# Bidirectional selective-scan layer with soft expert routing, experts and merge

A Trainium2 kernel in raw Bass, and a series of changes to it. Each change is traced through the code, then its result is given.

The sequence stage loops over `B` sequences, and each loop body runs 128 scan tiles. Per tile the scalar engine writes a decay into `e_ps` and a tanh into `f_ps`, the pool engine forms `g_ring`, the vector engine runs `scan`, `guard` and, on even tiles, `times_c`, and the tensor engine sums `v_ring` into `y_ps`. Around the tiles, 72 side slots for projections, convolutions, normalisation and routing share the two `side` banks at the tiles given by `slot_tiles`, and their follow-up steps run a fixed number of tiles (the lag) later. Semaphore counts, several of them offset by `CR`, order the engines and protect the rings and banks. Expert and merge stages then process the routed slots from DRAM.

## The inputs

The reference program's inputs, by name, type and shape:

~~~text
L0_attn_x: float32 [16, 512, 256]
L0_attn_in_proj_w: float32 [1024, 256]
L0_attn_conv_w: float32 [512, 1, 4]
L0_attn_conv_b: float32 [512]
L0_attn_x_proj_w: float32 [48, 512]
L0_attn_dt_proj_w: float32 [512, 16]
L0_attn_dt_proj_b: float32 [512]
L0_attn_A_log: float32 [512, 16]
L0_attn_D: float32 [512]
L0_attn_out_proj_w: float32 [256, 512]
L0_attn_conv_b_w: float32 [512, 1, 4]
L0_attn_conv_b_b: float32 [512]
L0_attn_x_proj_b_w: float32 [48, 512]
L0_attn_dt_proj_b_w: float32 [512, 16]
L0_attn_dt_proj_b_b: float32 [512]
L0_attn_A_b_log: float32 [512, 16]
L0_attn_D_b: float32 [512]
L0_ffn_norm_g: float32 [256]
L0_ffn_norm_b: float32 [256]
L0_ffn_slot_g: float32 [256]
L0_ffn_slot_b: float32 [256]
L0_ffn_scale: float32 [1]
L0_ffn_slot_embeds: float32 [16, 64, 256]
L0_ffn_Wg: float32 [16, 256, 512]
L0_ffn_bg: float32 [16, 512]
L0_ffn_Wu: float32 [16, 256, 512]
L0_ffn_bu: float32 [16, 512]
L0_ffn_Wd: float32 [16, 512, 256]
L0_ffn_bd: float32 [16, 256]
~~~

## The kernel

This version passes the check below. Parts that the changes do not touch are left out, as marked.

~~~python
from contextlib import ExitStack
import math
import concourse.bass as bass
from concourse import mybir
F32 = mybir.dt.float32
I32 = mybir.dt.int32
ALU = mybir.AluOpType
ACT = mybir.ActivationFunctionType
AX_X = mybir.AxisListType.X
P = 128
LN_EPS = 1e-5
SCAN_EPS = 1e-12
HALF_NEG_LN_EPS = -0.5 * math.log(SCAN_EPS)
def halves(t):
    return t.rearrange("p a b -> p (a b)")
def make_identity(eng, ident, done):
    eng.memset(ident[:], 0.0).then_inc(done, 1)
    eng.wait_ge(done, 1)
    eng.affine_select(out=ident[:], in_=ident[:], compare_op=ALU.not_equal, fill=1.0, base=0,
                      pattern=[[-1, P]], channel_multiplier=1).then_inc(done, 1)
NORM_STEPS = 2 + 3 + 3 * 3 + 1
def norm_step(dve, k, link, src, dst, stats, mv, rstd, tmp, done):
    rows = src.shape[1]
    var = mv[:, :, 1]
    if k == 0:
        for t in range(rows):
            ins = dve.bn_stats(stats[:, t], src[:, t])
        link(ins)
    elif k == 1:
        dve.memset(tmp[:], 0.0)
        for t in range(rows):
            ins = dve.bn_aggr(mv[:, t], stats[:, t])
        link(ins)
    elif k == 2:
        link(dve.tensor_scalar(var, var, LN_EPS, None, ALU.add))
    elif k == 3:
        link(dve.tensor_scalar(tmp[:].bitcast(I32), var.bitcast(I32), 1, None, ALU.arith_shift_right))
    elif k == 4:
        link(dve.tensor_scalar(rstd[:].bitcast(I32), tmp[:].bitcast(I32), -1.0, float(0x5F3759DF), ALU.mult, ALU.add))
    elif k < NORM_STEPS - 1:
        if (k - 5) % 3 == 0:
            link(dve.scalar_tensor_tensor(out=tmp[:], in0=rstd[:], scalar=-0.5, in1=rstd[:], op0=ALU.mult, op1=ALU.mult))
        elif (k - 5) % 3 == 1:
            link(dve.tensor_tensor(tmp[:], tmp[:], var, ALU.mult))
        else:
            link(dve.scalar_tensor_tensor(out=rstd[:], in0=tmp[:], scalar=1.5, in1=rstd[:], op0=ALU.add, op1=ALU.mult))
    else:
        for t in range(rows):
            ins = dve.tensor_scalar(dst[:, t], src[:, t], mv[:, t, 0:1], rstd[:, t:t + 1], ALU.subtract, ALU.mult)
        ins.then_inc(done, 1)
NORM_LINKS = NORM_STEPS - 1
def norm_steps(dve, link, src, dst, stats, mv, rstd, tmp, done):
    for k in range(NORM_STEPS):
        norm_step(dve, k, link, src, dst, stats, mv, rstd, tmp, done)
def timetable():
    order = """
        res0 conv1_0 out0 out1 out2 out3 conv1_1 res1 conv1_2 res2 conv1_3 res3 x1_0 dt1_0 dt1_1 xnT0 xnT1
        rows0 rows1 dt1_2 cols0 cols1 rowsT0 rowsT1 dt1_3 colsT0 colsT1 slots0 slots1
        rows2 rows3 cols2 cols3 rowsT2 rowsT3 colsT2 in0_0 colsT3 in0_1 slots2 in0_2 slots3 in0_3 conv0_0
        rows4 conv0_1 rows5 conv0_2 cols4 cols5 conv0_3 rowsT4 rowsT5 x0_0 colsT4 colsT5 slots4 slots5 dt0_0
        rows6 rows7 dt0_1 cols6 cols7 dt0_2 dt0_3 rowsT6 rowsT7 colsT6 colsT7 slots6 slots7"""
    return [(name[:-1].rstrip("_"), int(name[-1])) for name in order.split()]
WEIGHT = {"out": 2.0, "res": 3.4, "conv0": 5.2, "conv1": 5.2, "x0": 4.4, "x1": 4.4, "dt0": 5.0, "dt1": 5.0, "in0": 2.2,
          "xnT": 0.8, "rows": 3.3, "cols": 3.4, "rowsT": 1.0, "colsT": 1.0, "slots": 2.2}
IN_TILE = 64
def slot_tiles(table, last, seg):
    tiles, first_in = [], table.index(("in0", 0))
    for slots, begin, end in ((table[:first_in], 0, IN_TILE), (table[first_in:], IN_TILE, last)):
        turns = [t for t in range(begin, end) if t % seg >= 3]
        total, before = sum(WEIGHT[kind] for kind, _ in slots), 0.0
        for kind, _ in slots:
            tile = turns[int(before / total * len(turns))]
            tiles.append(max([tile] + tiles[-1:] + [t + 2 for t in tiles[-2:-1]]))
            before += WEIGHT[kind]
    return tiles
PROLOGUE = ("in0", "conv0", "x0", "dt0")
EPILOGUE = ("out", "xnT", "rows", "cols", "rowsT", "colsT", "slots")
def sequence_stage(nc, xT, x, in_wT, conv_w, conv_b, x_wT, dt_wT, dt_b, A_log, D, out_wT,
                   slot_e, slot_g, slot_b, scale, norm_g, norm_b, bc_scr, x1_scr, pT_scr, rinv_scr, sT_scr):
    B, L, DM = x.shape
    DI = in_wT.shape[1] // 2
    NDIR, R, _ = dt_wT.shape
    N = A_log.shape[-1]
    KC = conv_w.shape[-1]
    KM, KI, LT = DM // P, DI // P, L // P
    S = slot_e.shape[0]
    E = sT_scr.shape[0]
    SE = S // E
    ST = S // P
    HS = 512
    PAD = KC - 1
    PAIRS = KI // 2
    SEG = 2 * N
    TILES = NDIR * PAIRS * SEG
    assert L == 512 and KI == 4 and KM == 2 and LT == 4 and S == 2 * HS and N == 16
    TABLE = timetable()
    SLOTS = len(TABLE)
    PRO = [s for s, (k, _) in enumerate(TABLE) if k in PROLOGUE]
    EPI = [s for s, (k, _) in enumerate(TABLE) if k in EPILOGUE]
    tile_of = slot_tiles(TABLE, TILES - 6, SEG)
    SKIPS = {10: ((0, 0, 0),), 14: ((0, 1, 0),), 26: ((1, 0, 0),), 29: ((1, 1, 0),),
             38: ((0, 0, 1),), 42: ((0, 1, 1),), 50: ((1, 0, 1),), 54: ((1, 1, 1),)}
    NORM_TILE = 14
    CR = 256
    VR = 6
    RING = [i % 3 for i in range(TILES // 2)]
    RING[-1] = 1
    def slots_at(t, kinds):
        return [s for s in range(SLOTS) if tile_of[s] == t and TABLE[s][0] in kinds]
    def chunk_of(t):
        return (t // SEG) % PAIRS * 2 + t % 2
    def dir_of(t):
        return t // (PAIRS * SEG)
    def state_of(t):
        return t % SEG // 2
    with ExitStack() as ctx:
        def sb(name, shape):
            return ctx.enter_context(nc.sbuf_tensor(name, shape, F32))
        def sem(name):
            return ctx.enter_context(nc.semaphore(name))
        y_ps = ctx.enter_context(nc.psum_tensor("y_ps", [P, 2, 512], F32))
        e_ps = ctx.enter_context(nc.psum_tensor("e_ps", [P, 2, 512], F32))
        f_ps = ctx.enter_context(nc.psum_tensor("f_ps", [P, 2, 512], F32))
        side = ctx.enter_context(nc.psum_tensor("side", [P, 2, 512], F32))
        w_in = sb("w_in", [P, KM, 2 * DI])
        w_conv = sb("w_conv", [P, NDIR, KI, KC])
        b_conv_half = sb("b_conv_half", [P, NDIR, KI])
        w_x = sb("w_x", [P, NDIR, KI, R + 2 * N])
        w_dt = sb("w_dt", [R, NDIR, DI])
        b_dt = sb("b_dt", [P, NDIR, KI])
        d_skip = sb("d_skip", [P, NDIR, KI])
        w_out = sb("w_out", [P, KI, DM])
        a_neg = sb("a_neg", [P, NDIR, KI, N])
        a_neg_half = sb("a_neg_half", [P, NDIR, KI, N])
        guard_bias = sb("guard_bias", [P, 1])
        one = sb("one", [P, 1])
        ident = sb("ident", [P, P])
        conv_diag = sb("conv_diag", [P, NDIR, KI, KC, P])
# ... lines 139 to 152 left out
        x1 = sb("x1", [P, LT, DM])
        xn = sb("xn", [P, LT, DM])
        xnT = sb("xnT", [P, KM, L])
        stats, mv = sb("stats", [P, LT, 6]), sb("mv", [P, LT, 2])
        rstd, tmp = sb("rstd", [P, LT]), sb("tmp", [P, LT])
        se = dt[0][:].rearrange("p a (b c) -> p (a b) c", c=DM)
        sg_bc, sb_bc = xn[:, 0], xn[:, 1]
        row_max, row_sum, row_inv = sb("row_max", [P, LT]), sb("row_sum", [P, LT]), sb("row_inv", [P, LT])
        col_max, col_sum, col_inv = sb("col_max", [P, ST]), sb("col_sum", [P, ST]), sb("col_inv", [P, ST])
        b_ring, c_ring = sb("b_ring", [P, 3, L]), sb("c_ring", [P, 3, L])
        g_ring = sb("g_ring", [P, 4, L])
        s_ring = sb("s_ring", [P, 3, L])
        z_ring = sb("z_ring", [P, 3, L])
        v_ring = sb("v_ring", [P, VR, L])
        row_t = sb("row_t", [P, S])
        se_stats = row_t[:, 0:6 * ST].rearrange("p (a b) -> p a b", b=6)
        se_mv = row_t[:, 6 * ST:8 * ST].rearrange("p (a b) -> p a b", b=2)
        se_rstd, se_tmp = row_t[:, 8 * ST:9 * ST], row_t[:, 9 * ST:10 * ST]
        scale_bc = row_t[:, 10 * ST:10 * ST + 1]
        rowT_ring = sb("rowT_ring", [P, 2, L])
        disp_ring = sb("disp_ring", [P, 2, L])
        dispT_ring = sb("dispT_ring", [P, 2, L])
        sT_ring = sb("sT_ring", [P, 2, KM, P])
        w_loaded, ident_done, init_done, const_done, a_exp_done = (
            sem(n) for n in ("w_loaded", "ident_done", "init_done", "const_done", "a_exp_done"))
        sp_steps = sem("sp_steps")
        se_normed, se_done, seT_ps, seT_done = sem("se_normed"), sem("se_done"), sem("seT_ps"), sem("seT_done")
        xT_loaded, x_loaded, bc_stored = sem("xT_loaded"), sem("x_loaded"), sem("bc_stored")
        side_done = sem("side_done")
        side_free = [sem(f"side_free{q}") for q in range(2)]
        u0_done, u1_done, gate_done = sem("u0_done"), sem("u1_done"), sem("gate_done")
        exp_done, one_done, fix_done, ln_done = sem("exp_done"), sem("one_done"), sem("fix_done"), sem("ln_done")
        max_done, dt_done, rsum_done, dtu_done = sem("max_done"), sem("dt_done"), sem("rsum_done"), sem("dtu_done")
        f_ready, g_done, scan_done, z_done = sem("f_ready"), sem("g_done"), sem("scan_done"), sem("z_done")
        v_even, v_odd, v_used = sem("v_even"), sem("v_odd"), sem("v_used")
        y_evac, yg_done = sem("y_evac"), sem("yg_done")
        chain, x1_done, xn_normed = (
            sem(n) for n in ("chain", "x1_done", "xn_normed"))
        rmax_done, prob_done, rinv_done = sem("rmax_done"), sem("prob_done"), sem("rinv_done")
        cmax_done, cinv_done, disp_done = sem("cmax_done"), sem("cinv_done"), sem("disp_done")
        x1_stored, rinv_stored = sem("x1_stored"), sem("rinv_stored")
        u_done = (u0_done, u1_done)
        b_loaded = [sem(f"b_loaded{k}") for k in range(3)]
        c_loaded = [sem(f"c_loaded{k}") for k in range(3)]
        rowT_stored = [sem(f"rowT_stored{k}") for k in range(2)]
        sT_stored = [sem(f"sT_stored{k}") for k in range(2)]
        NW = 15
        class At:
            def __init__(self, mode, b, eng):
                self.mode, self.b = mode, b
                if mode == "loop":
                    self.slot0 = eng.snap(b * SLOTS + len(PRO))
                    self.half0 = eng.snap(b * (SLOTS // 2))
                    self.ahead = eng.snap(b + 1)
            def done(self, s):
                if self.mode == "loop":
                    return self.slot0 + (s + 1)
                return PRO.index(s) + 1 if self.mode == "pro" else len(PRO) + B * SLOTS + EPI.index(s) + 1
            def bank(self, s):
                return (len(PRO) + s) % 2 if self.mode == "loop" else (self.done(s) - 1) % 2
            def freed(self, s, more=1):
                if self.mode == "loop":
                    return self.half0 + ((len(PRO) + s) // 2 + more + CR)
                return (self.done(s) - 1) // 2 + more + CR
            def seq(self, d):
                if self.mode == "loop":
                    return self.ahead if d == 0 else self.b
                return 0 if self.mode == "pro" else B
        block = ctx.enter_context(nc.Block())
        @block.sync
        def _(sp):
            sp.dma_start(w_in[:], in_wT.rearrange("(k p) n -> p k n", p=P)).then_inc(w_loaded, 16)
            sp.dma_start(w_out[:], out_wT.rearrange("(k p) n -> p k n", p=P)).then_inc(w_loaded, 16)
            sp.dma_start(w_dt[:], dt_wT.rearrange("d r n -> r d n")).then_inc(w_loaded, 16)
            for dst, src in ((w_conv, conv_w), (b_conv_half, conv_b), (w_x, x_wT), (b_dt, dt_b), (d_skip, D), (a_neg, A_log)):
# ... lines 228 to 235 left out
            def go():
                sp.sem_inc(sp_steps, 1)
            def store_bc(at, d):
                s = TABLE.index(("x0", 0) if d == 0 else ("x1", 0))
                row = bass.ds(at.seq(d), 1) if at.mode == "loop" else slice(0, 1)
                sp.wait_ge(side_free[at.bank(s)], at.freed(s))
                go()
                sp.dma_start(bc_scr[row, d].rearrange("o m l -> (o m) l"), xdbl[R:R + 2 * N]).then_inc(bc_stored, 16)
            def load(at, i, c):
                d, n = i // (PAIRS * N), i % N
                ring, loaded = ((b_ring, b_loaded), (c_ring, c_loaded))[c]
                last = max(j for j in range(i - TILES // 2, i) if RING[j % (TILES // 2)] == RING[i])
                if c == 0:
                    sp.wait_ge(g_done, at.b * TILES + (2 * last + 2 + CR))
                else:
                    sp.wait_ge(v_even, at.b * (TILES // 2) + (last + 1 + CR))
                    sp.wait_ge(v_odd, at.b * (TILES // 2) + (last + 1 + CR))
                if i % (PAIRS * N) == 0 and c == 0:
                    sp.wait_ge(bc_stored, (at.b * 2 + (d + 1)) * 16)
# ... lines 255 to 257 left out
            def store_rowT(at, i):
                row = bass.ds(at.seq(1), 1)
                s = TABLE.index(("rowsT", i))
                sp.wait_ge(side_free[at.bank(s)], at.freed(s))
                t, half = i // 2, i % 2
                dst = pT_scr[row, :, half * 4:half * 4 + 4, t * P:(t + 1) * P].rearrange("o p c l -> (o p) c l")
                go()
                sp.dma_start(dst, rowT_ring[:, i % 2].rearrange("p (c l) -> p c l", c=4)).then_inc(rowT_stored[i % 2], 16)
            def store_sT(at, i):
                s = TABLE.index(("slots", i))
                sp.wait_ge(side_free[at.bank(s)], at.freed(s))
                go()
                for k in range(KM):
                    dst = sT_scr[i * (P // SE):(i + 1) * (P // SE), k].rearrange("e p (b s) -> b p e s", s=SE)
                    dst = dst[bass.ds(at.seq(1), 1)].rearrange("o p e s -> (o p) e s")
                    sp.dma_start(dst, sT_ring[:, i % 2, k].rearrange("p (e s) -> p e s", s=SE)).then_inc(sT_stored[i % 2], 16)
            def store_x1(at):
                sp.wait_ge(x1_done, at.seq(1) + (1 + CR))
                go()
                sp.dma_start(x1_scr[bass.ds(at.seq(1), 1)].rearrange("o (t p) d -> p (o t) d", p=P), x1[:]).then_inc(x1_stored, 16)
            def store_rinv(at):
                sp.wait_ge(rinv_done, at.seq(1) + (1 + CR))
                go()
                sp.dma_start(rinv_scr[bass.ds(at.seq(1), 1)].rearrange("o p t -> (o p) t"), row_inv[:]).then_inc(rinv_stored, 16)
# ... lines 282 to 287 left out
            def side_stores(at, t):
                for s in slots_at(t, ("x0", "x1", "rowsT", "slots", "xnT")):
                    kind, i = TABLE[s]
                    if kind == "x0":
                        store_bc(at, 0)
# ... lines 293 to 300 left out
            def steps(at, load_next_x):
                load(at, 0, 0)
                for i in range(TILES // 2):
                    if i + 1 < TILES // 2:
                        load(at, i + 1, 0)
                    load(at, i, 1)
# ... lines 307 to 314 left out
                    if i == 28:
                        sp.wait_ge(gate_done, (at.b + 1) * KI)
                        go()
                        load_next_x()
                for t in range(TILES - 10, TILES):
                    side_stores(at, t)
                store_rinv(at)
# ... lines 322 to 327 left out
            with sp.Fori(B, B + 1, 1) as b:
                at = At("epi", b, sp)
                at.seq = lambda d: b
                for s in EPI:
                    kind, i = TABLE[s]
                    if kind == "xnT" and i == 0:
                        store_x1(at)
# ... lines 335 to 346 left out
        def _(pool):
# ... lines 348 to 350 left out
            def dtu_of_pair(at, s, chunks):
                kind, c = TABLE[s]
                d = int(kind[-1])
                pool.wait_ge(dt_done, at.seq(d) * 4 + (d * PAIRS + c // 2 + 1))
                for q in chunks:
                    pool.tensor_tensor(dtu[d][:, q], dt[d][:, q], u[d][:, q, PAD:], ALU.mult).then_inc(dtu_done, 1)
            pro = At("pro", None, pool)
            for s in PRO:
                if TABLE[s] in (("dt0", 1), ("dt0", 3)):
                    dtu_of_pair(pro, s, (TABLE[s][1] - 1, TABLE[s][1]))
            with pool.Fori(0, B, 1) as b:
                at = At("loop", b, pool)
                t0 = pool.snap(b * TILES)
                t0_half = pool.snap(b * (TILES // 2))
                def inputs(t):
                    d, c, i = dir_of(t), chunk_of(t), t // 2
                    if t % (TILES // NDIR) == 0:
                        pool.wait_ge(dtu_done, b * 8 + (d + 1) * KI)
                    k = RING[i]
                    loaded = (b_loaded if t % 2 == 0 else c_loaded)[k]
                    pool.wait_ge(loaded, b * (RING.count(k) * 16) + (RING[:i].count(k) + 1) * 16)
                    pool.wait_ge(scan_done, t0 + (t - 3 + CR))
                    pool.tensor_tensor(g_ring[:, t % 4], dtu[d][:, c], b_ring[:, k], ALU.mult).then_inc(g_done, 1)
                inputs(0)
                inputs(1)
                for t in range(TILES):
                    if t + 2 < TILES:
                        inputs(t + 2)
                    if t % 2 == 1:
# ... lines 380 to 382 left out
                    for lag in (8, 9):
                        for s in slots_at(t - lag, ("dt0", "dt1")):
                            if TABLE[s][1] % 2 == 1:
                                dtu_of_pair(at, s, (TABLE[s][1] - 9 + lag,))
        @block.scalar
        def _(act):
# ... lines 389 to 395 left out
            def side_step(at, s, lag):
                kind, i = TABLE[s]
                src, free = side[:, at.bank(s)], side_free[at.bank(s)]
                d = int(kind[-1]) if kind[-1] in "01" else None
                if lag == 2 and kind not in ("out", "cols"):
                    act.wait_ge(side_done, at.done(s))
# ... lines 402 to 410 left out
                    elif kind in ("x0", "x1"):
# ... lines 412 to 414 left out
                        c_rows = src[R + N:R + 2 * N]
                        act.activation(xdbl[R + N:R + 2 * N], c_rows if d == 0 else c_rows[:, ::-1], ACT.Copy,
                                       scale=0.5).then_inc(free, 1)
                    elif kind in ("dt0", "dt1"):
# ... lines 419 to 452 left out
                if kind == "cols" and lag == 3:
                    act.wait_ge(cmax_done, at.seq(1) * ST + (i + 1))
                    act.activation(disp_ring[:, i % 2], src, ACT.Exp, bias=col_max[:, i:i + 1],
                                   accum_out=col_sum[:, i:i + 1]).then_inc(free, 1)
# ... lines 457 to 460 left out
            with act.Fori(0, B, 1) as b:
                at = At("loop", b, act)
                t0 = act.snap(b * TILES)
                t0_half = act.snap(b * (TILES // 2))
                seq4 = act.snap(b * 4)
                def decay(t):
                    d, c, n = dir_of(t), chunk_of(t), state_of(t)
                    if t % (TILES // NDIR) == 0:
                        act.wait_ge(dt_done, seq4 + (d + 1) * PAIRS)
                    act.wait_ge(scan_done, t0 + (t - 1 + CR))
                    act.activation(e_ps[:, t % 2], dt[d][:, c], ACT.Exp, scale=a_neg[:, d, c, n:n + 1])
                decay(0)
                for t in range(TILES):
                    d, c, n = dir_of(t), chunk_of(t), state_of(t)
                    if t + 1 < TILES:
                        decay(t + 1)
                    if t % (TILES // NDIR) == 0:
                        act.wait_ge(rsum_done, b * 8 + (d + 1) * KI)
                    if t % 2 == 0:
                        act.wait_ge(v_even, t0_half + (t // 2 + CR))
                    else:
                        act.wait_ge(z_done, t0 + (t - 1 + CR))
                    act.activation(f_ps[:, t % 2], rsum[d][:, c], ACT.Tanh,
                                   scale=a_neg_half[:, d, c, n:n + 1], bias=guard_bias[:]).then_inc(f_ready, 1)
                    for s in range(SLOTS):
                        side_step(at, s, t - tile_of[s])
            epi = At("epi", None, act)
            for s in EPI:
# ... lines 489 to 491 left out
        def _(dve):
# ... lines 493 to 506 left out
            def link(ins):
                links[0] += 1
                ins.then_inc(chain, 1)
                dve.wait_ge(chain, links[0])
# ... lines 511 to 531 left out
            def side_step(at, s, lag):
                kind, i = TABLE[s]
                src, free = side[:, at.bank(s)], side_free[at.bank(s)]
                if kind == "out" and lag == 2:
# ... lines 536 to 548 left out
                if kind in ("dt0", "dt1"):
# ... lines 550 to 569 left out
                    if lag in (8, 9) and i % 2 == 1:
                        dve.wait_ge(dt_done, pairs)
                        c = i - 9 + lag
                        rsum_c, dt_c = rsum[d][:, c], dt[d][:, c]
                        dve.memset(rsum_c[:, L - 1:L] if d == 0 else rsum_c[:, 0:1], 0.0)
                        out, data = (rsum_c[:, 0:L - 1], dt_c[:, 1:L]) if d == 0 else (rsum_c[:, 1:L], dt_c[:, 0:L - 1])
                        if d == 0:
                            out, data = out[:, ::-1], data[:, ::-1]
# ... lines 578 to 588 left out
                if kind == "cols":
                    if lag == 2:
                        dve.wait_ge(side_done, at.done(s))
                        dve.tensor_reduce(col_max[:, i:i + 1], src, AX_X, ALU.max, negate=True).then_inc(cmax_done, 1)
                    if lag == 4:
                        dve.wait_ge(free, at.freed(s))
                        dve.reciprocal(col_inv[:, i:i + 1], col_sum[:, i:i + 1]).then_inc(cinv_done, 1)
                    if lag == 5:
                        dve.wait_ge(cinv_done, at.seq(1) * ST + (i + 1))
                        dve.tensor_scalar(disp_ring[:, i % 2], disp_ring[:, i % 2], col_inv[:, i:i + 1], None,
                                          ALU.mult).then_inc(disp_done, 1)
            def norm_part(at, k):
                before = at.seq(1) * (2 * NORM_LINKS) + LINKS0
                if k == 0:
                    s = TABLE.index(("out", LT - 1))
                    dve.wait_ge(side_free[at.bank(s)], at.freed(s))
                elif k == NORM_STEPS:
                    dve.wait_ge(x1_done, at.seq(1) + (1 + CR))
                else:
                    dve.wait_ge(chain, before + (k if k < NORM_STEPS else k - 1))
                norm_step(dve, k % NORM_STEPS, lambda ins: ins.then_inc(chain, 1),
                          x1, x1 if k < NORM_STEPS else xn, stats, mv, rstd, tmp, x1_done if k < NORM_STEPS else xn_normed)
            def y_out(at, part):
                pair = slice(0, 2) if part in (1, 3) else slice(2, 4)
                if part in (1, 2):
                    dve.tensor_copy(yg[:, pair], y_ps[:]).then_inc(y_evac, 1)
                else:
                    dve.tensor_tensor(yg[:, pair], y_ps[:], yg[:, pair], ALU.add).then_inc(y_evac, 1)
            def y_gate(at, part):
                pair = slice(0, 2) if part == 3 else slice(2, 4)
                dve.wait_ge(y_evac, at.seq(1) * 4 + (part + 1))
                dve.tensor_tensor(yg[:, pair], yg[:, pair], res_gate[:, pair], ALU.mult).then_inc(yg_done, 1)
            pro = At("pro", None, dve)
            for s in PRO:
                for lag in range(2, 10):
                    side_step(pro, s, lag)
            with dve.Fori(0, B, 1) as b:
                at = At("loop", b, dve)
                t0 = dve.snap(b * TILES)
                def norms(t, j):
                    k = (t - NORM_TILE) * 2 + j
                    if 0 <= k < 2 * NORM_STEPS:
                        norm_part(at, k)
                def scan(t):
                    flip = (lambda ap: ap) if dir_of(t) == 0 else (lambda ap: ap[:, ::-1])
                    dve.wait_ge(f_ready, t0 + max(t, 1))
                    dve.wait_ge(g_done, t0 + (t + 1 + CR))
                    if t == 0:
                        dve.wait_ge(z_done, t0 + CR)
                    dve.tensor_tensor_scan(flip(s_ring[:, t % 3]), flip(e_ps[:, t % 2]), flip(g_ring[:, t % 4]), 0.0,
                                           ALU.mult, ALU.add).then_inc(scan_done, 1)
                def guard(t):
                    z = f_ps[:, 0] if t % 2 == 0 else z_ring[:, t // 2 % 3]
                    dve.wait_ge(f_ready, t0 + (t + 1))
                    dve.wait_ge(scan_done, t0 + (t + 1 + CR))
                    dve.scalar_tensor_tensor(out=z, in0=f_ps[:, t % 2], scalar=1.0, in1=s_ring[:, t % 3],
                                             op0=ALU.add, op1=ALU.mult).then_inc(z_done, 1)
                def times_c(t):
                    dve.wait_ge(z_done, t0 + (t + 1 + CR))
                    dve.wait_ge(v_used, t0 + ((t - VR + 2 if t else 0) + CR))
                    dve.tensor_tensor(v_ring[:, t % VR], f_ps[:, 0], c_ring[:, RING[t // 2]], ALU.mult).then_inc(v_even, 1)
                scan(0)
                for t in range(TILES):
                    part = t // SEG
                    if t % SEG == 2:
                        dve.wait_ge(v_used, t0 + (t - 2 + CR))
                        y_out(at, part)
                    if t % SEG == 3 and part in (0, 3):
                        y_gate(at, part)
                    norms(t, 0)
                    guard(t)
                    if t + 1 < TILES:
                        scan(t + 1)
                    if t % 2 == 0:
                        times_c(t)
                    norms(t, 1)
                    for s in range(SLOTS):
                        side_step(at, s, t - tile_of[s])
            epi = At("epi", None, dve)
            dve.wait_ge(v_used, B * TILES + CR)
            y_out(epi, 0)
            y_gate(epi, 0)
            for s in EPI:
                if TABLE[s] == ("xnT", 0):
                    for k in range(2 * NORM_STEPS):
                        norm_part(epi, k)
                for lag in range(2, 10):
                    side_step(epi, s, lag)
        @block.tensor
        def _(pe):
            pe.wait_ge(ident_done, 2)
            pe.wait_ge(se_done, 1)
            for k in range(KM):
                for h in range(2):
                    if k > 0:
                        pe.wait_ge(seT_done, h + 1)
                    for t in range(4):
                        mm = pe.transpose(side[:, h, t * P:(t + 1) * P], se[:, h * 4 + t, k * P:(k + 1) * P], ident[:])
                    mm.then_inc(seT_ps, 1)
            pe.wait_ge(seT_done, 4)
            pe.wait_ge(const_done, 1)
            pe.sem_inc(v_used, CR)
            def fill(at, s):
                kind, i = TABLE[s]
                bank = side[:, at.bank(s)]
                def read(kind, i):
                    other = TABLE.index((kind, i))
                    if at.bank(other) != at.bank(s):
                        pe.wait_ge(side_free[at.bank(other)], at.freed(other))
                pe.wait_ge(side_free[at.bank(s)], at.freed(s, 0))
                if kind in ("in0", "res"):
                    if kind == "in0" and i == 0:
                        pe.wait_ge(xT_loaded, at.seq(0) * 16 + 16)
                    m = i if kind == "in0" else KI + i
                    for k in range(KM):
                        mm = pe.matmul(bank, w_in[:, k, m * P:(m + 1) * P], xT_t[:, k], start=(k == 0), stop=(k == KM - 1))
# ... lines 705 to 721 left out
                elif kind == "out":
                    if i == 0:
                        pe.wait_ge(yg_done, at.seq(1) * 2 + 1)
                    for c in range(KI):
                        mm = pe.matmul(bank[:, 0:DM], yg[:, c, i * P:(i + 1) * P], w_out[:, c], start=(c == 0), stop=(c == KI - 1))
# ... lines 727 to 747 left out
                elif kind == "colsT":
                    pe.wait_ge(disp_done, at.seq(1) * ST + (i + 1))
                    for t in range(LT):
                        mm = pe.transpose(bank[:, t * P:(t + 1) * P], disp_ring[:, i % 2, t * P:(t + 1) * P], ident[:])
# ... lines 752 to 761 left out
            with pe.Fori(0, B, 1) as b:
                at = At("loop", b, pe)
                t0_half = pe.snap(b * (TILES // 2))
                for turn in range(TILES + 2):
                    t = turn - 2
                    if t >= 0:
                        if t % SEG == 0:
                            pe.wait_ge(y_evac, b * 4 + (t // SEG + 1))
                        if t % 2 == 0:
                            pe.wait_ge(v_even, t0_half + (t // 2 + 1 + CR))
                        else:
                            pe.wait_ge(v_odd, t0_half + (t // 2 + 1 + CR))
                        pe.matmul(y_ps[:, t % 2], ident[:], v_ring[:, t % VR], start=(state_of(t) == 0), stop=True,
# ... lines 775 to 778 left out
                    for s in range(SLOTS):
                        if tile_of[s] == turn:
                            fill(at, s)
            epi = At("epi", None, pe)
            for s in EPI:
                fill(epi, s)
def expert_stage(nc, sT_scr, Wg, bg, Wu, bu, Wd, bd, eo_scr):
    E, KM, _, ROWS = sT_scr.shape
    F, DO = Wd.shape[1:]
    B = eo_scr.shape[0]
    SE = ROWS // (B + 1)
    ROWS = B * SE
    KF = F // P
    NT = min(512, ROWS)
    HALVES, RT = ROWS // NT, ROWS // P
    UNITS = HALVES * KF
    NB = P // SE
    with ExitStack() as ctx:
        def sb(name, shape):
            return ctx.enter_context(nc.sbuf_tensor(name, shape, F32))
        def sem(name):
            return ctx.enter_context(nc.semaphore("x_" + name))
        gate_ps = ctx.enter_context(nc.psum_tensor("x_gate", [P, 2, 512], F32))
        up_ps = ctx.enter_context(nc.psum_tensor("x_up", [P, 2, 512], F32))
        down_ps = ctx.enter_context(nc.psum_tensor("x_down", [P, 4, 512], F32))
# ... lines 804 to 812 left out
        eo = [sb(f"x_eo{q}", [P, RT, DO]) for q in range(2)]
        in_loaded = [sem(f"in_loaded{q}") for q in range(2)]
        gate_done, up_done, act_done, h_done = sem("gate_done"), sem("up_done"), sem("act_done"), sem("h_done")
        down_done, eo_done = sem("down_done"), sem("eo_done")
        eo_stored = [sem(f"eo_stored{q}") for q in range(2)]
        LOADS = 7
        block = ctx.enter_context(nc.Block())
        @block.sync
        def _(sp):
            def load(e, q):
                one = bass.ds(e, 1)
                sp.wait_ge(eo_done, e * RT)
                sp.dma_start(xT[q][:], sT_scr[one, :, :, SE:].rearrange("o k p r -> p (o k) r")).then_inc(in_loaded[q], 16)
                sp.dma_start(wg[q][:], Wg[one].rearrange("o (k p) f -> p (o k) f", p=P)).then_inc(in_loaded[q], 16)
                sp.dma_start(wu[q][:], Wu[one].rearrange("o (k p) f -> p (o k) f", p=P)).then_inc(in_loaded[q], 16)
                sp.dma_start(wd[q][:], Wd[one].rearrange("o (k p) f -> p (o k) f", p=P)).then_inc(in_loaded[q], 16)
                sp.dma_start(bd_bc[q][:], bd[one].broadcast_to([P, DO])).then_inc(in_loaded[q], 16)
                sp.dma_start(bg_t[q][:], bg[one].rearrange("o p k -> (o p) k")).then_inc(in_loaded[q], 16)
                sp.dma_start(bu_t[q][:], bu[one].rearrange("o p k -> (o p) k")).then_inc(in_loaded[q], 16)
            def store(e, q):
                sp.wait_ge(eo_done, (e + 2) * RT)
                for n in range(NB):
                    dst = eo_scr.rearrange("(t n) (e s) o -> e n s t o", n=NB, s=SE)[bass.ds(e, 1), n]
                    sp.dma_start(dst.rearrange("e s t o -> (e s) t o"),
                                 eo[q][n * SE:(n + 1) * SE]).then_inc(eo_stored[q], 16)
# ... lines 838 to 851 left out
        def _(act):
            with act.Fori(0, E // 2, 1) as e2:
                for q in range(2):
                    for i in range(UNITS):
                        c, done = i % KF, q * UNITS + i + 1
                        act.wait_ge(gate_done, e2 * (2 * UNITS) + done)
                        act.wait_ge(h_done, e2 * (2 * UNITS) + done)
                        act.activation(act_t[:, i % 4], gate_ps[:, i % 2, 0:NT], ACT.Gelu,
                                       bias=bg_t[q][:, c:c + 1]).then_inc(act_done, 1)
# ... lines 861 to 902 left out
def merge_stage(nc, pT_scr, rinv_scr, x1_scr, eo_scr, out):
    _, _, ST, L = pT_scr.shape
    B, _, DM = out.shape
    LT = L // P
    with ExitStack() as ctx:
        def sb(name, shape):
            return ctx.enter_context(nc.sbuf_tensor(name, shape, F32))
        def sem(name):
            return ctx.enter_context(nc.semaphore("m_" + name))
        acc = ctx.enter_context(nc.psum_tensor("m_acc", [P, 2, LT, 512], F32))
# ... lines 913 to 919 left out
        rstd, tmp = sb("m_rstd", [P, LT]), sb("m_tmp", [P, LT])
        in_loaded = [sem(f"in_loaded{q}") for q in range(2)]
        acc_done, y_done, chain, out_done = sem("acc_done"), sem("y_done"), sem("chain"), sem("out_done")
        stored = [sem(f"stored{q}") for q in range(2)]
        block = ctx.enter_context(nc.Block())
        @block.sync
        def _(sp):
            def load(b, q):
                one = bass.ds(b, 1)
                row = bass.ds(b + 1, 1)
                sp.wait_ge(out_done, b)
                sp.dma_start(pT[q][:], pT_scr[row].rearrange("o p t l -> (o p) t l")).then_inc(in_loaded[q], 16)
                sp.dma_start(eo[q][:], eo_scr[one].rearrange("o (t p) d -> p (o t) d", p=P)).then_inc(in_loaded[q], 16)
                sp.dma_start(x1[q][:], x1_scr[row].rearrange("o (t p) d -> p (o t) d", p=P)).then_inc(in_loaded[q], 16)
                sp.dma_start(rinv[q][:], rinv_scr[row].rearrange("o p t -> (o p) t")).then_inc(in_loaded[q], 16)
            def store(b, q):
                sp.wait_ge(out_done, b + 2)
                sp.dma_start(out[bass.ds(b, 1)].rearrange("o (t p) d -> p (o t) d", p=P), out_t[q][:]).then_inc(stored[q], 16)
# ... lines 938 to 952 left out
        def _(dve):
            PER = NORM_LINKS
# ... lines 955 to 959 left out
                    def link(ins):
                        count[0] += 1
                        ins.then_inc(chain, 1)
                        dve.wait_ge(chain, b2 * (2 * PER) + count[0])
# ... lines 964 to 975 left out
        def _(pe):
            with pe.Fori(0, B // 2, 1) as b2:
                for q in range(2):
                    pe.wait_ge(in_loaded[q], (b2 + 1) * (4 * 16))
                    pe.wait_ge(y_done, (b2 + 1) * (2 * LT))
                    for t in range(LT):
                        for s in range(ST):
                            mm = pe.matmul(acc[:, q, t, 0:DM], pT[q][:, s, t * P:(t + 1) * P], eo[q][:, s],
                                           start=(s == 0), stop=(s == ST - 1))
                        mm.then_inc(acc_done, 1)
def build(nc, a, out):
    x = a["x"]
    B, L, DM = x.shape
    N = a["A_log"].shape[-1]
    E, DM, F = a["Wg"].shape
    S = a["slots"].shape[0]
    x1 = nc.dram_tensor("x1_scr", (B + 1, L, DM), F32).ap()
    pT = nc.dram_tensor("pT_scr", (B + 1, P, S // P, L), F32).ap()
    rinv = nc.dram_tensor("rinv_scr", (B + 1, P, L // P), F32).ap()
    sT = nc.dram_tensor("sT_scr", (E, DM // P, P, (B + 1) * (S // E)), F32).ap()
    eo = nc.dram_tensor("eo_scr", (B, S, DM), F32).ap()
    bc = nc.dram_tensor("bc_scr", (B + 1, 2, 2 * N, L), F32).ap()
# ... lines 998 to 1002 left out
def kernel(**inputs):
# ... lines 1004 to 1009 left out
    def chunked(v):
        return np.moveaxis(v.reshape(v.shape[0], -1, P, *v.shape[2:]), 2, 0)
# ... lines 1012 to 1032 left out
    for name, v in data.items():
        arrays[f"in_{name}"] = np.ascontiguousarray(v)
        aps[name] = nc.dram_tensor(f"in_{name}", v.shape, mybir.dt.from_np(v.dtype), kind="ExternalInput").ap()
    out = nc.dram_tensor("out", at["x"].shape, F32, kind="ExternalOutput").ap()
# ... lines 1037 to 1040 left out
~~~

## The check

Each version is built for the chip and then run in the instruction-level simulator with its race detector on. The run must end, and the outputs must be finite and agree with the reference within bounds. A version can fail by a data race (a PSUM bank conflict among them), a semaphore race, a deadlock, NaN or inf, wrong values, a read of memory that it has not written, or a refusal by the build. The simulator fills memory that was never written with NaN and refuses most reads of bytes that still belong to an earlier tile.

## Change 1, to the kernel above

~~~diff
--- before.py
+++ after.py
@@ -97,10 +97,10 @@
     SLOTS = len(TABLE)
     PRO = [s for s, (k, _) in enumerate(TABLE) if k in PROLOGUE]
     EPI = [s for s, (k, _) in enumerate(TABLE) if k in EPILOGUE]
-    tile_of = slot_tiles(TABLE, TILES - 6, SEG)
+    tile_of = slot_tiles(TABLE, TILES - 3, SEG)
     SKIPS = {10: ((0, 0, 0),), 14: ((0, 1, 0),), 26: ((1, 0, 0),), 29: ((1, 1, 0),),
              38: ((0, 0, 1),), 42: ((0, 1, 1),), 50: ((1, 0, 1),), 54: ((1, 1, 1),)}
-    NORM_TILE = 14
+    NORM_TILE = 12
     CR = 256
     VR = 6
     RING = [i % 3 for i in range(TILES // 2)]
@@ -185,7 +185,7 @@
         max_done, dt_done, rsum_done, dtu_done = sem("max_done"), sem("dt_done"), sem("rsum_done"), sem("dtu_done")
         f_ready, g_done, scan_done, z_done = sem("f_ready"), sem("g_done"), sem("scan_done"), sem("z_done")
         v_even, v_odd, v_used = sem("v_even"), sem("v_odd"), sem("v_used")
-        y_evac, yg_done = sem("y_evac"), sem("yg_done")
+        y_evac, y_summed, yg_done = sem("y_evac"), sem("y_summed"), sem("yg_done")
         chain, x1_done, xn_normed = (
             sem(n) for n in ("chain", "x1_done", "xn_normed"))
         rmax_done, prob_done, rinv_done = sem("rmax_done"), sem("prob_done"), sem("rinv_done")
@@ -656,11 +656,14 @@
                     if t % SEG == 3 and part in (0, 3):
                         y_gate(at, part)
                     norms(t, 0)
-                    guard(t)
-                    if t + 1 < TILES:
+                    if t % 2 == 0:
+                        guard(t)
                         scan(t + 1)
-                    if t % 2 == 0:
                         times_c(t)
+                    else:
+                        if t + 1 < TILES:
+                            scan(t + 1)
+                        guard(t)
                     norms(t, 1)
                     for s in range(SLOTS):
                         side_step(at, s, t - tile_of[s])
~~~

The change moves `NORM_TILE` to 12, lets side slots run up to `TILES - 3`, declares `y_summed`, and issues `scan(t + 1)` before `guard(t)` on odd tiles. Two things are to be checked: whether every reader of an `s_ring` slot finishes before the reordered `scan` overwrites it, and whether vector work that frees `out3`'s `side` bank precedes the `side_free` wait in `norm_part`.

`scan(t + 1)` writes the `s_ring` slot of tile t - 2, whose printed reader is `guard(t - 2)`. For odd t its `f_ready` wait covers the tanh of tile t. That tanh waited on `z_done` at `t0 + (t - 1 + CR)`, which counts guards 0 to t - 2. The slot is free.

The first slot group spreads weight 106.6 over 58 turns. `out3` has 14.6 ahead of it, giving index 7, tile 10. The scalar step excludes `"out"`; the vector step is `if kind == "out" and lag == 2:`, at the end of iteration 12.

In iteration 12 `norms(t, 0)` already gives k = 0, and `norm_part` waits for ten frees of bank 0 beyond `CR`. Nine exist: seven prologue slots, `conv1_0` and `out1`. Slot 7, the bank's next user, cannot be filled before the tenth. The Trainium skill (PSUM — Partial Sum Buffer) calls the vector queue strict FIFO, so the evacuation stays behind the wait. `scan(13)` is never issued, `decay(15)` needs fourteen scans and has thirteen, and all engines stop.

Verdict: it deadlocks.

Result: the version deadlocked.

~~~text
DeadlockException: Deadlock detected!
simulate(): machine quiescent with 15 timeline(s) still parked — deadlock:
  Core 0: DVE waits for ACT, ACT waits for DVE.
  The program has branches, so an instruction said to be still to come may never run.
  Core 0: DVE is stuck at I-4705 (BNStats, kernel.py:27): side_free0 (Sem114) is 265 and must be >= 266. ACT I-2964 (Activation, kernel.py:410) adds 1 on each pass of its loop, and ACT is stuck in that loop at I-3016; 58 more instructions would add to it.
  Core 0: ACT is stuck at I-3016 (Activation, kernel.py:471): scan_done (Sem129) is 269 and must be >= 270. DVE I-4526 (TensorScalarPtr, kernel.py:638) adds 1 on each 
~~~

## Change 2, to the kernel above

~~~diff
--- before.py
+++ after.py
@@ -54,10 +54,10 @@
         norm_step(dve, k, link, src, dst, stats, mv, rstd, tmp, done)
 def timetable():
     order = """
-        res0 conv1_0 out0 out1 out2 out3 conv1_1 res1 conv1_2 res2 conv1_3 res3 x1_0 dt1_0 dt1_1 xnT0 xnT1
+        res0 conv1_0 out0 out1 out2 out3 conv1_1 conv1_2 conv1_3 res1 res2 x1_0 dt1_0 res3 dt1_1 xnT0 xnT1
         rows0 rows1 dt1_2 cols0 cols1 rowsT0 rowsT1 dt1_3 colsT0 colsT1 slots0 slots1
-        rows2 rows3 cols2 cols3 rowsT2 rowsT3 colsT2 in0_0 colsT3 in0_1 slots2 in0_2 slots3 in0_3 conv0_0
-        rows4 conv0_1 rows5 conv0_2 cols4 cols5 conv0_3 rowsT4 rowsT5 x0_0 colsT4 colsT5 slots4 slots5 dt0_0
+        rows2 rows3 cols2 cols3 rowsT2 rowsT3 colsT2 in0_0 colsT3 in0_1 slots2 in0_2 slots3 in0_3 conv0_0 conv0_1
+        rows4 rows5 conv0_2 cols4 cols5 conv0_3 rowsT4 rowsT5 x0_0 colsT4 colsT5 slots4 slots5 dt0_0
         rows6 rows7 dt0_1 cols6 cols7 dt0_2 dt0_3 rowsT6 rowsT7 colsT6 colsT7 slots6 slots7"""
     return [(name[:-1].rstrip("_"), int(name[-1])) for name in order.split()]
 WEIGHT = {"out": 2.0, "res": 3.4, "conv0": 5.2, "conv1": 5.2, "x0": 4.4, "x1": 4.4, "dt0": 5.0, "dt1": 5.0, "in0": 2.2,
@@ -66,7 +66,7 @@
 def slot_tiles(table, last, seg):
     tiles, first_in = [], table.index(("in0", 0))
     for slots, begin, end in ((table[:first_in], 0, IN_TILE), (table[first_in:], IN_TILE, last)):
-        turns = [t for t in range(begin, end) if t % seg >= 3]
+        turns = [t for t in range(begin, end) if t % seg >= 4]
         total, before = sum(WEIGHT[kind] for kind, _ in slots), 0.0
         for kind, _ in slots:
             tile = turns[int(before / total * len(turns))]
@@ -97,10 +97,10 @@
     SLOTS = len(TABLE)
     PRO = [s for s, (k, _) in enumerate(TABLE) if k in PROLOGUE]
     EPI = [s for s, (k, _) in enumerate(TABLE) if k in EPILOGUE]
-    tile_of = slot_tiles(TABLE, TILES - 6, SEG)
+    tile_of = slot_tiles(TABLE, TILES - 3, SEG)
     SKIPS = {10: ((0, 0, 0),), 14: ((0, 1, 0),), 26: ((1, 0, 0),), 29: ((1, 1, 0),),
              38: ((0, 0, 1),), 42: ((0, 1, 1),), 50: ((1, 0, 1),), 54: ((1, 1, 1),)}
-    NORM_TILE = 14
+    NORM_TILE = 12
     CR = 256
     VR = 6
     RING = [i % 3 for i in range(TILES // 2)]
@@ -185,7 +185,7 @@
         max_done, dt_done, rsum_done, dtu_done = sem("max_done"), sem("dt_done"), sem("rsum_done"), sem("dtu_done")
         f_ready, g_done, scan_done, z_done = sem("f_ready"), sem("g_done"), sem("scan_done"), sem("z_done")
         v_even, v_odd, v_used = sem("v_even"), sem("v_odd"), sem("v_used")
-        y_evac, yg_done = sem("y_evac"), sem("yg_done")
+        y_evac, y_summed, yg_done = sem("y_evac"), sem("y_summed"), sem("yg_done")
         chain, x1_done, xn_normed = (
             sem(n) for n in ("chain", "x1_done", "xn_normed"))
         rmax_done, prob_done, rinv_done = sem("rmax_done"), sem("prob_done"), sem("rinv_done")
@@ -656,11 +656,14 @@
                     if t % SEG == 3 and part in (0, 3):
                         y_gate(at, part)
                     norms(t, 0)
-                    guard(t)
-                    if t + 1 < TILES:
+                    if t % 2 == 0:
+                        guard(t)
                         scan(t + 1)
-                    if t % 2 == 0:
                         times_c(t)
+                    else:
+                        if t + 1 < TILES:
+                            scan(t + 1)
+                        guard(t)
                     norms(t, 1)
                     for s in range(SLOTS):
                         side_step(at, s, t - tile_of[s])
~~~

The change reorders `timetable`, takes the first four tiles of each segment out of `turns`, extends the slots to `TILES - 3`, sets `NORM_TILE` to 12, and swaps `scan` and `guard` on odd tiles. Two things are to be checked: whether `out3`'s bank is freed before `norm_part` waits on its `side_free`, and whether every lag of `dt0_3` and `slots7` falls within `TILES`.

With `t % seg >= 4` the first group has 56 turns for weight 106.6. `out3` has 14.6 ahead of it, giving index 7, tile 11. Its vector step, `if kind == "out" and lag == 2:`, therefore stands in iteration 13. `NORM_TILE = 12` makes `norms(t, 0)` produce k = 0 in iteration 12.

There `norm_part` waits for ten frees of bank 0 beyond `CR`. Seven prologue slots, `conv1_0` and `out1` give nine. The tenth is `out3`, one iteration later in a queue that the Trainium skill (PSUM — Partial Sum Buffer) calls strict FIFO. `out2`, at tile 10, is due at the end of iteration 12 and is held too, so `fill` for `conv1_1` waits for its bank. `decay(15)` asks for fourteen scans and thirteen are issued. No engine can release the vector engine.

The second group has 53 turns for weight 103.0. `dt0_3` lands on 118, so lag 9 is 127. `slots7` lands on 125, so lag 2 is 127. Both fit in 128 tiles; the stop comes far earlier.

Verdict: it deadlocks.

Result: the version deadlocked.

~~~text
DeadlockException: Deadlock detected!
simulate(): machine quiescent with 31 timeline(s) still parked — deadlock:
  core 0 I-2034: parked on SemWait { wait: SyncWait { sync_type: semaphore, id: 130, ant_name: Some("z_done"), wait_mode: sem_ge_reg, wait_value: None, wait_reg: Some("Pool_tmp_2031") }, receive_overhead_ns: 35 }
  core 0 I-2037: parked on DeviceAcquire { device: Engine { engine: Pool, component: WAIT_STAGE }, role: OTHER, parts: DeviceParts { mask: 65535, mode: 0 } }
  core 0 I-287: parked on SemWait { wait: SyncWait { sync_type: semaphore, id: 131, ant_name: Some("v_even"), wait_mode: sem_ge_reg, wait_value: None, wait_reg: Some("SP_tmp_283") }, receive_overhead_ns: 0 }
[cut]
~~~

## Change 3, to the kernel above

This one passes the check and is taken as given; a later change starts from it.

~~~diff
--- before.py
+++ after.py
@@ -189,7 +189,8 @@
         chain, x1_done, xn_normed = (
             sem(n) for n in ("chain", "x1_done", "xn_normed"))
         rmax_done, prob_done, rinv_done = sem("rmax_done"), sem("prob_done"), sem("rinv_done")
-        cmax_done, cinv_done, disp_done = sem("cmax_done"), sem("cinv_done"), sem("disp_done")
+        cmax_done, cexp_done, cinv_done, disp_done = (
+            sem(n) for n in ("cmax_done", "cexp_done", "cinv_done", "disp_done"))
         x1_stored, rinv_stored = sem("x1_stored"), sem("rinv_stored")
         u_done = (u0_done, u1_done)
         b_loaded = [sem(f"b_loaded{k}") for k in range(3)]
~~~

## Change 4, on top of change 3

~~~diff
--- before.py
+++ after.py
@@ -54,10 +54,10 @@
         norm_step(dve, k, link, src, dst, stats, mv, rstd, tmp, done)
 def timetable():
     order = """
-        res0 conv1_0 out0 out1 out2 out3 conv1_1 res1 conv1_2 res2 conv1_3 res3 x1_0 dt1_0 dt1_1 xnT0 xnT1
+        res0 conv1_0 out0 out1 out2 out3 conv1_1 conv1_2 conv1_3 res1 res2 x1_0 dt1_0 res3 dt1_1 xnT0 xnT1
         rows0 rows1 dt1_2 cols0 cols1 rowsT0 rowsT1 dt1_3 colsT0 colsT1 slots0 slots1
-        rows2 rows3 cols2 cols3 rowsT2 rowsT3 colsT2 in0_0 colsT3 in0_1 slots2 in0_2 slots3 in0_3 conv0_0
-        rows4 conv0_1 rows5 conv0_2 cols4 cols5 conv0_3 rowsT4 rowsT5 x0_0 colsT4 colsT5 slots4 slots5 dt0_0
+        rows2 rows3 cols2 cols3 rowsT2 rowsT3 colsT2 in0_0 colsT3 in0_1 slots2 in0_2 slots3 in0_3 conv0_0 conv0_1
+        rows4 rows5 conv0_2 cols4 cols5 conv0_3 rowsT4 rowsT5 x0_0 colsT4 colsT5 slots4 slots5 dt0_0
         rows6 rows7 dt0_1 cols6 cols7 dt0_2 dt0_3 rowsT6 rowsT7 colsT6 colsT7 slots6 slots7"""
     return [(name[:-1].rstrip("_"), int(name[-1])) for name in order.split()]
 WEIGHT = {"out": 2.0, "res": 3.4, "conv0": 5.2, "conv1": 5.2, "x0": 4.4, "x1": 4.4, "dt0": 5.0, "dt1": 5.0, "in0": 2.2,
@@ -185,7 +185,7 @@
         max_done, dt_done, rsum_done, dtu_done = sem("max_done"), sem("dt_done"), sem("rsum_done"), sem("dtu_done")
         f_ready, g_done, scan_done, z_done = sem("f_ready"), sem("g_done"), sem("scan_done"), sem("z_done")
         v_even, v_odd, v_used = sem("v_even"), sem("v_odd"), sem("v_used")
-        y_evac, yg_done = sem("y_evac"), sem("yg_done")
+        y_evac, y_summed, yg_done = sem("y_evac"), sem("y_summed"), sem("yg_done")
         chain, x1_done, xn_normed = (
             sem(n) for n in ("chain", "x1_done", "xn_normed"))
         rmax_done, prob_done, rinv_done = sem("rmax_done"), sem("prob_done"), sem("rinv_done")
@@ -657,11 +657,14 @@
                     if t % SEG == 3 and part in (0, 3):
                         y_gate(at, part)
                     norms(t, 0)
-                    guard(t)
-                    if t + 1 < TILES:
+                    if t % 2 == 0:
+                        guard(t)
                         scan(t + 1)
-                    if t % 2 == 0:
                         times_c(t)
+                    else:
+                        if t + 1 < TILES:
+                            scan(t + 1)
+                        guard(t)
                     norms(t, 1)
                     for s in range(SLOTS):
                         side_step(at, s, t - tile_of[s])
~~~

The change groups the `conv1` slots ahead of `res1`, makes smaller moves in `timetable`, declares `y_summed`, and issues `scan(t + 1)` before `guard(t)` on odd tiles. Two things are to be checked: whether `guard(t - 2)` has finished with its `s_ring` slot when `scan(t + 1)` writes it, and whether each moved slot's inputs and `side` bank become ready without a circular wait.

`s_ring` has three slots, so `scan(t + 1)` takes the one that `guard(t - 2)` read. On odd t its `f_ready` wait asks for t + 1 tanh results. The last of them, for tile t, waited on `z_done` at `t0 + (t - 1 + CR)`, which counts guards 0 to t - 2. `guard(t)` reads slot `t % 3`, which this scan does not touch.

Slot s waits for `at.freed(s, 0)`, and `t + 2 for t in tiles[-2:-1]` keeps it at least two tiles behind its bank's last user. The new tiles are 14 and 17 for `conv1_2` and `conv1_3`, 20, 22 and 29 for `res1` to `res3`, 24 for `x1_0` and 26 for `dt1_0`. The `res` slots read `w_in` and `xT_t`; the printed `load_next_x` at `i == 28` comes after `gate_done`.

At turn 24 the tensor engine has issued `y_ps` products for 23 tiles. `times_c(26)` needs 22, and the tanh of tile 26 stands ahead of the scalar engine's lag-2 wait for `x1_0`, so the vector engine reaches the side steps of iteration 26. The largest vector lag, 9 by `range(2, 10)`, puts `conv1_3` at 26. `conv0_1` at 76 stands seven tiles after `in0_1`. No wait closes a circle.

Verdict: it passes the check.

Result: the version passed the check.

## Change 5, on top of change 4

~~~diff
--- before.py
+++ after.py
@@ -66,7 +66,7 @@
 def slot_tiles(table, last, seg):
     tiles, first_in = [], table.index(("in0", 0))
     for slots, begin, end in ((table[:first_in], 0, IN_TILE), (table[first_in:], IN_TILE, last)):
-        turns = [t for t in range(begin, end) if t % seg >= 3]
+        turns = [t for t in range(begin, end) if t % seg >= 4]
         total, before = sum(WEIGHT[kind] for kind, _ in slots), 0.0
         for kind, _ in slots:
             tile = turns[int(before / total * len(turns))]
@@ -97,7 +97,7 @@
     SLOTS = len(TABLE)
     PRO = [s for s, (k, _) in enumerate(TABLE) if k in PROLOGUE]
     EPI = [s for s, (k, _) in enumerate(TABLE) if k in EPILOGUE]
-    tile_of = slot_tiles(TABLE, TILES - 6, SEG)
+    tile_of = slot_tiles(TABLE, TILES - 3, SEG)
     SKIPS = {10: ((0, 0, 0),), 14: ((0, 1, 0),), 26: ((1, 0, 0),), 29: ((1, 1, 0),),
              38: ((0, 0, 1),), 42: ((0, 1, 1),), 50: ((1, 0, 1),), 54: ((1, 1, 1),)}
     NORM_TILE = 14
@@ -185,7 +185,7 @@
         max_done, dt_done, rsum_done, dtu_done = sem("max_done"), sem("dt_done"), sem("rsum_done"), sem("dtu_done")
         f_ready, g_done, scan_done, z_done = sem("f_ready"), sem("g_done"), sem("scan_done"), sem("z_done")
         v_even, v_odd, v_used = sem("v_even"), sem("v_odd"), sem("v_used")
-        y_evac, y_summed, yg_done = sem("y_evac"), sem("y_summed"), sem("yg_done")
+        y_evac, yg_done = sem("y_evac"), sem("yg_done")
         chain, x1_done, xn_normed = (
             sem(n) for n in ("chain", "x1_done", "xn_normed"))
         rmax_done, prob_done, rinv_done = sem("rmax_done"), sem("prob_done"), sem("rinv_done")
~~~

The change starts `turns` at the fifth tile of each segment, lets side slots run up to `TILES - 3`, and removes the declaration of `y_summed`. Two things are to be checked: whether every lagged step of `dt0_3` and `slots7` is issued before the loop body ends, and whether `out3`'s `side_free` increment still precedes the first `norm_part` in vector program order.

The second group now has 53 turns, 68 to 95 and 100 to 124, for weight 103.0. `dt0_3` has 89.6 ahead of it: index 46, tile 118. Its last vector step is under `if lag in (8, 9) and i % 2 == 1:`, so lag 9 falls in iteration 127, the last of 128. The pool engine's `slots_at(t - lag, ("dt0", "dt1"))` reaches it there as well.

The two-tile rule puts `colsT6`, `colsT7`, `slots6` and `slots7` on 122, 123, 124 and 125. The scalar step at lag 2 for `slots7` is iteration 127, and `range(TILES - 10, TILES)` on the sync engine covers tile 125. These steps are issued inside the body.

In the first group 56 turns carry weight 106.6, and `out3` with 14.6 ahead lands on 11. Its vector step ends iteration 13. `norms(t, 0)` first gives k = 0 in iteration 14, so the tenth free of bank 0 stands ahead of its wait. No printed instruction names `y_summed`, so removing it leaves no count short.

Verdict: it passes the check.

Result: the version passed the check.

## Change 6, to the kernel above

~~~diff
--- before.py
+++ after.py
@@ -66,7 +66,7 @@
 def slot_tiles(table, last, seg):
     tiles, first_in = [], table.index(("in0", 0))
     for slots, begin, end in ((table[:first_in], 0, IN_TILE), (table[first_in:], IN_TILE, last)):
-        turns = [t for t in range(begin, end) if t % seg >= 3]
+        turns = [t for t in range(begin, end) if t % seg >= 4]
         total, before = sum(WEIGHT[kind] for kind, _ in slots), 0.0
         for kind, _ in slots:
             tile = turns[int(before / total * len(turns))]
@@ -185,7 +185,7 @@
         max_done, dt_done, rsum_done, dtu_done = sem("max_done"), sem("dt_done"), sem("rsum_done"), sem("dtu_done")
         f_ready, g_done, scan_done, z_done = sem("f_ready"), sem("g_done"), sem("scan_done"), sem("z_done")
         v_even, v_odd, v_used = sem("v_even"), sem("v_odd"), sem("v_used")
-        y_evac, yg_done = sem("y_evac"), sem("yg_done")
+        y_evac, y_summed, yg_done = sem("y_evac"), sem("y_summed"), sem("yg_done")
         chain, x1_done, xn_normed = (
             sem(n) for n in ("chain", "x1_done", "xn_normed"))
         rmax_done, prob_done, rinv_done = sem("rmax_done"), sem("prob_done"), sem("rinv_done")
@@ -656,11 +656,14 @@
                     if t % SEG == 3 and part in (0, 3):
                         y_gate(at, part)
                     norms(t, 0)
-                    guard(t)
-                    if t + 1 < TILES:
+                    if t % 2 == 0:
+                        guard(t)
                         scan(t + 1)
-                    if t % 2 == 0:
                         times_c(t)
+                    else:
+                        if t + 1 < TILES:
+                            scan(t + 1)
+                        guard(t)
                     norms(t, 1)
                     for s in range(SLOTS):
                         side_step(at, s, t - tile_of[s])
~~~

The change starts `turns` at the fifth tile of each segment, declares `y_summed`, and issues `scan(t + 1)` before `guard(t)` on odd tiles. Two things are to be checked: whether `out3`'s later tile still has its bank freed before `NORM_TILE`, and whether the waits among `f_ready`, `scan_done` and `z_done` protect `s_ring` and `e_ps` without forming a cycle.

`t % seg >= 4` leaves 56 turns for the first group's 106.6. `out3`, with 14.6 ahead, goes to tile 11, and its lag 2 ends vector iteration 13. `norm_part` with k = 0 comes in iteration 14, where bank 0 must show ten frees: seven prologue slots, `conv1_0`, `out1` and `out3`. The tenth is ahead in the queue.

On odd t `scan(t + 1)` needs the tanh of tile t, which needs t - 1 guards, ending with `guard(t - 2)`, the last reader of that `s_ring` slot. On even t the tanh needs `v_even` at t / 2, hence `times_c(t - 2)`, which waited for the same guard. `decay(t + 1)` needs t scans, ending with `scan(t - 1)`, the last reader of its `e_ps` bank.

The Trainium skill (PSUM — Partial Sum Buffer) gives the scalar queue as strict FIFO, and `decay(t + 1)` stands ahead of that tanh. Each of these waits leads back to vector work already issued: none asks for `guard(t)` before `scan(t + 1)`. Among these waits, every path from a scan back to another scan falls in tile number, so no cycle forms.

Verdict: it passes the check.

Result: the version passed the check.
